# A change to a kernel

A Trainium2 kernel in Tile for eight cores. Each change is traced through the code before it is run; then its result is given, and at the end why.

## The inputs

From the reference program:

~~~python
kernel_name = 'mk_flamingo_gated_d1_seqx_r4_073d47'
~~~

The reference program's inputs, by name, type and shape, before any split over the cores:

~~~text
x: bfloat16 [32, 128, 256]
ctx_1024: bfloat16 [32, 128, 256]
g_xattn: bfloat16 [1]
g_ffn: bfloat16 [1]
L0_xattn_igate_w: bfloat16 [8, 768]
L0_xattn_igate_b: bfloat16 [8]
L0_xattn_fgate_w: bfloat16 [8, 768]
L0_xattn_fgate_b: bfloat16 [8]
L0_xattn_ln_scale: bfloat16 [256]
L0_ffn_wg: bfloat16 [256, 8]
L0_ffn_w1: bfloat16 [8, 256, 1024]
L0_ffn_b1: bfloat16 [8, 1024]
L0_ffn_w2: bfloat16 [8, 1024, 256]
L0_ffn_b2: bfloat16 [8, 256]
~~~

## The kernel

This version passes the check below. Parts that the changes do not touch are left out, as marked.

~~~python
import numpy as np
from concourse import mybir
import concourse.bass as bass
F32 = mybir.dt.float32
BF16 = mybir.dt.bfloat16
U32 = mybir.dt.uint32
I32 = mybir.dt.int32
ALU = mybir.AluOpType
ACT = mybir.ActivationFunctionType
AX = mybir.AxisListType
ET = mybir.EngineType
NB = 4
S = 128
D = 256
NH = 8
DH = 32
E = 8
H = 1024
HC = 8
C = 96
# ... lines 21 to 28 left out
def kernel(tc, ins, outs):
    nc = tc.nc
    x, ctx = ins["x"], ins["ctx_1024"]
    out = outs[0]
    w1, b1, w2, b2 = ins["L0_ffn_w1"], ins["L0_ffn_b1"], ins["L0_ffn_w2"], ins["L0_ffn_b2"]
    wg = ins["L0_ffn_wg"]
    with (
        tc.sbuf_pool(name="const", bufs=1) as cp,
        tc.sbuf_pool(name="work", bufs=2) as wp,
        tc.psum_pool(name="psum", bufs=8) as pp,
        tc.manual_schedule(engines={ET.PE, ET.Activation, ET.DVE, ET.Pool, ET.SP}),
    ):
# ... lines 41 to 67 stand in the diff
            b = cp.tile([128, HC, D], BF16, name=f"w2_{e}")
            nc.sync.dma_start(out=a[:], in_=w1[e].rearrange("(c p) h -> p c h", p=128))
            nc.sync.dma_start(out=b[:], in_=w2[e].rearrange("(c p) d -> p c d", p=128))
            w1_sb.append(a)
            w2_sb.append(b)
        def warm(n, cols=512):
            wt = one([128, 512], F32, "wt")
            for _ in range(n):
                nc.tensor.matmul(wt[:, 0:cols], lhsT=ones_b[:], rhs=ones_w[:, 0:cols], start=True, stop=True)
        ident = cp.tile([128, 128], BF16, name="ident")
        ident_f = cp.tile([128, 128], F32, name="ident_f")
        ones_b = cp.tile([128, 128], BF16, name="ones_b")
        ones_w = cp.tile([128, 512], BF16, name="ones_w")
        maskT = cp.tile([128, 128], BF16, name="maskT")
        ustrict = cp.tile([128, 128], BF16, name="ustrict")
        wpad = cp.tile([128, 7, NB, 64], BF16, name="wpad")
        a_st = cp.tile([128, 128], BF16, name="a_st")
        m_st = cp.tile([128, 128], BF16, name="m_st")
        zeros_f = cp.tile([32, 128], F32, name="zeros_f")
        mean_b = cp.tile([128, 128], BF16, name="mean_b")
        eps5 = cp.tile([128, 1], F32, name="eps5")
# ... lines 89 to 96 stand in the diff
        nc.vector.memset(wpad[:], 0.0)
        nc.vector.memset(eps5[:], 1e-5)
        nc.vector.memset(lnq[:], float(-0.5 * np.log(DH)))
        nc.vector.memset(brow[:], 0.0)
        nc.gpsimd.affine_select(out=ident[:], in_=ident[:], compare_op=ALU.not_equal, fill=1.0,
                                base=0, pattern=[[-1, 128]], channel_multiplier=1)
        nc.gpsimd.tensor_copy(ident_f[:], ident[:])
        nc.gpsimd.affine_select(out=maskT[:], in_=maskT[:], compare_op=ALU.is_ge, fill=MASKED,
                                base=0, pattern=[[1, 128]], channel_multiplier=-1)
        nc.gpsimd.memset(a_st[:], 0.0)
        nc.gpsimd.memset(m_st[:], 0.0)
        nc.gpsimd.memset(zeros_f[:], 0.0)
        sel = cp.tile([128, 32], BF16, name="sel")
        nc.gpsimd.tensor_add(sel[:], ident[:, 0:32], ident[:, 32:64])
        nsel = cp.tile([128, 32], BF16, name="nsel")
        nc.gpsimd.tensor_scalar_mul(nsel[:], sel[:], -1.0)
# ... lines 113 to 119 stand in the diff
        kT = [cp.tile([128, 2, 2, S], BF16, name=f"kT{g}") for g in range(2)]
# ... lines 121 to 147 stand in the diff
            brow[0:1, :].rearrange("p (k b h) -> p k b h", k=2, b=NB),
# ... lines 149 to 171 stand in the diff
                for n, c in enumerate((2, 3, 4, 5)):
# ... lines 173 to 178 stand in the diff
                pair = [one([128, 4, S], F32, "qk") for _ in range(2)]
                tiles += pair
                for i in range(2):
                    for c in range(2):
                        for j2 in range(2):
                            r0 = 32 * (2 * jj + j2)
                            o = pair[j2][:, 2 * i + c, :]
                            nc.tensor.matmul(o, lhsT=kT[g][r0:r0 + 32, c, i, :], rhs=xT[g][r0:r0 + 32, c, i, :],
                                             start=True, stop=False)
                            nc.tensor.matmul(o, lhsT=kT[g][r0:r0 + 32, c, i, :], rhs=nmu[g][r0:r0 + 32, i, :],
                                             start=False, stop=True)
                yield tiles
# ... lines 191 to 234 stand in the diff
        lt_tab = cp.tile([128, 8, 8], F32, name="lt_tab")
        nc.gpsimd.affine_select(out=ustrict[:], in_=ones_b[:], compare_op=ALU.is_gt, fill=0.0,
                                base=0, pattern=[[1, 128]], channel_multiplier=-1)
        nc.gpsimd.iota(iota1[:], pattern=[[1, C]], base=1, channel_multiplier=0,
                       allow_small_or_imprecise_dtypes=True)
        nc.gpsimd.iota(iota8[:], pattern=[[1, E]], base=0, channel_multiplier=0,
                       allow_small_or_imprecise_dtypes=True)
        nc.gpsimd.memset(mhalf[:], -0.5)
# ... lines 243 to 269 stand in the diff
            L = one([128, 4, S], F32, "L")
            nc.tensor.matmul(L[:], lhsT=ident[:], rhs=maskT[:].unsqueeze(1).to_broadcast([128, 4, S]),
# ... lines 272 to 287 stand in the diff
        x2 = cp.tile([128, NB, D], F32, name="x2")
        x2n = cp.tile([128, NB, D], BF16, name="x2n")
        m12 = cp.tile([128, NB, 3, E], BF16, name="m12")
        gk = cp.tile([128, NB, 2], F32, name="gk")
        posm = cp.tile([128, NB, E], BF16, name="posm")
        pos = cp.tile([128, NB, 2, E], F32, name="pos")
        P = [cp.tile([128, 2, E, C], BF16, name=f"P{g}") for g in range(2)]
        xg = [cp.tile([128, 2, E, C], BF16, name=f"xg{g}") for g in range(2)]
        def rstd_pool(mv, name):
            ve = wp.tile([128, 2], F32, name=name + "_ve")
            nc.gpsimd.tensor_scalar_add(ve[:], mv[:, :, 1], 1e-5)
            r = wp.tile([128, 2], F32, name=name)
            nc.gpsimd.tensor_tensor(out=r[:], in0=ve[:], in1=mhalf[:], op=ALU.pow)
            return r
        def rstd_act(mv, name):
            ve = wp.tile([128, 2], F32, name=name + "_ve")
            nc.scalar.activation(ve[:], mv[:, :, 1], ACT.Ln, bias=eps5[:])
            r = wp.tile([128, 2], F32, name=name)
            nc.scalar.activation(r[:], ve[:], ACT.Exp, scale=-0.5)
            return r
        def weigh(g, qks, cT):
            for j in range(4):
                nc.vector.tensor_tensor(out=cT[:, :, j].rearrange("p b c s -> p b (c s)"),
                                        in0=qks[j][:].rearrange("p (b c) s -> p b (c s)", b=2),
                                        in1=dT[g][:, :, j].rearrange("p b c s -> p b (c s)"), op=ALU.mult)
        def weigh_batch(g, i, qks, cT):
            for j in range(4):
                nc.vector.tensor_tensor(out=cT[:, i, j], in0=qks[j][:, 2 * i:2 * i + 2, :], in1=dT[g][:, i, j],
                                        op=ALU.mult)
        def value(g, i, cT):
            hv = one([128, NH, DH + 1], F32, "hv")
            for h in range(NH):
                nc.tensor.matmul(hv[:, h, :], lhsT=cT[:, i, h % 4, h // 4, :], rhs=vaug[:, 2 * g + i, h, :],
                                 start=(h == 0), stop=(h == 7))
            return hv
        def values(g, cT):
            hvs = []
            nr = wp.tile([128, 2, NH, 1], F32, name="nr")
            for i in range(2):
                hvs.append(value(g, i, cT))
                nc.vector.tensor_copy(nr[:, i, :, 0], hvs[i][:, :, DH])
            nc.vector.scalar_tensor_tensor(out=nr[:], in0=nr[:], scalar=-1.0, in1=nr[:], op0=ALU.mult, op1=ALU.max)
            return hvs, nr
        def normalize(g, hvs, nr):
            nc.vector.scalar_tensor_tensor(out=nr[:, :, :, 0], in0=nr[:, :, :, 0], scalar=1e-6,
                                           in1=en[:, 2 * g:2 * g + 2, :], op0=ALU.add, op1=ALU.max)
            nc.vector.reciprocal(nr[:], nr[:])
            hn = wp.tile([128, 2, NH, DH], F32, name="hn")
            for i in range(2):
                nc.vector.tensor_tensor(out=hn[:, i], in0=hvs[i][:, :, 0:DH],
                                        in1=nr[:, i].to_broadcast([128, NH, DH]), op=ALU.mult)
            return hn[:].rearrange("p b h d -> p b (h d)")
        def stats(src, name):
            mv = wp.tile([128, 2, 2], F32, name=name)
            sts = []
            for i in range(2):
                st = wp.tile([128, 6], F32, name=name + "_st")
                nc.vector.bn_stats(st[:], src(i))
                sts.append(st)
            for i in range(2):
                nc.vector.bn_aggr(mv[:, i, :], sts[i][:])
            return mv
        def scaled(hnf, mv):
            t = wp.tile([128, 2, D], F32, name="t")
            for i in range(2):
                nc.vector.scalar_tensor_tensor(out=t[:, i, :], in0=hnf[:, i, :], scalar=mv[:, i, 0:1], in1=lnsg[:],
                                               op0=ALU.subtract, op1=ALU.mult)
            return t
        def residual(g, t, r):
            for i in range(2):
                nc.vector.scalar_tensor_tensor(out=x2[:, 2 * g + i, :], in0=t[:, i, :], scalar=r[:, i:i + 1],
# ... lines 359 to 368 stand in the diff
            x2T = wp.tile([128, 2, 2, 2, 128], BF16, name="x2T")
            for n in range(2):
                xT_ps = one([128, 2, 2, 128], BF16, "xT_ps")
# ... lines 372 to 382 stand in the diff
                for n, (a, b) in enumerate(((0, 0), (0, 1), (1, 0))):
                    for c in range(2):
                        nc.tensor.matmul(lg[:, i, :], lhsT=x2T[:, a, i, c, :], rhs=wgh[:, b, c, :],
                                         start=(n == 0 and c == 0), stop=(n == 2 and c == 1))
            return lg
        def choose(g, lg):
            top = wp.tile([128, 2, 8], F32, name="top")
            idx = wp.tile([128, 2, 8], U32, name="idx")
            for i in range(2):
# ... lines 392 to 419 stand in the diff
            nc.tensor.matmul(pr[:], lhsT=ustrict[:], rhs=mg, start=True, stop=False)
            nc.tensor.matmul(pr[:, 1], lhsT=ones_b[:], rhs=mg[:, 0], start=False, stop=(g == 0))
            if g == 1:
                for n in range(2):
                    nc.tensor.matmul(pr[:, :, 0:2, :], lhsT=ones_b[:],
                                     rhs=m12[:, n:n + 1, 0:2, :].to_broadcast([128, 2, 2, E]),
                                     start=False, stop=(n == 1))
            nc.vector.scalar_tensor_tensor(out=posm[:, 2 * g:2 * g + 2, :], in0=pr[:, :, 2, :], scalar=1.0,
                                           in1=mg[:, :, 2, :], op0=ALU.add, op1=ALU.mult)
# ... lines 429 to 441 stand in the diff
            nc.gpsimd.tensor_tensor(out=dl[:], in0=dl[:], in1=r3[:], op=ALU.mult)
            th = wp.tile([128, 2], F32, name="th")
            nc.scalar.activation(th[:], dl[:], ACT.Tanh, scale=0.5)
# ... lines 445 to 526 stand in the diff
        hTs = {}
        def up(g, e):
            hT = wp.tile([128, HC, C], BF16, tag="hT", name="hT")
            hTs[(g, e)] = hT
            for hf in range(2):
                hps = one([128, 4, C], F32, "hps")
                for k in range(4):
                    hc = hf * 4 + k
                    for c in range(2):
                        nc.tensor.matmul(hps[:, k, :], lhsT=w1_sb[e][:, c, hc * 128:(hc + 1) * 128],
                                         rhs=xg[g][:, c, e, :], start=(c == 0), stop=(c == 1))
                if hf == 1 and (g == 1 or e in (0, 6, 7)):
                    hb = wp.tile([128, 4, C], F32, name="hb")
                    nc.vector.tensor_tensor(
                        out=hb[:], in0=hps[:],
                        in1=b1T[:, e * HC + 4:e * HC + 8].unsqueeze(2).to_broadcast([128, 4, C]), op=ALU.add)
                    nc.scalar.activation(hT[:, 4:8, :], hb[:], ACT.Gelu)
                else:
                    for k in range(4):
                        hc = hf * 4 + k
                        nc.scalar.activation(hT[:, hc, :], hps[:, k, :], ACT.Gelu,
                                             bias=b1T[:, e * HC + hc:e * HC + hc + 1])
        def down(g, e, halves=(0, 1)):
            hT = hTs[(g, e)]
            yp = one([128, len(halves), C], F32, "yp")
            for n, f in enumerate(halves):
# ... lines 553 to 556 left out
            nc.vector.tensor_tensor(out=yT[g][:, h0:h0 + n, e * C:(e + 1) * C], in0=yp[:],
                                    in1=b1T[:, 64 + 2 * e + h0:64 + 2 * e + h0 + n].unsqueeze(2).to_broadcast([128, n, C]),
                                    op=ALU.add)
        def back(g, ks):
            yb = one([128, len(ks), 2, 128], BF16, "yb")
            for n, k in enumerate(ks):
                for f in range(2):
                    nc.tensor.transpose(yb[:, n, f, :], yT[g][:, f, k * 128:(k + 1) * 128], ident[:])
# ... lines 565 to 567 left out
        def leftovers():
            flag = nc.values_load(over[0:1, 0:1], engines=[ET.PE, ET.Activation, ET.DVE, ET.SP, ET.Pool],
                                  min_val=0, max_val=1, skip_runtime_bounds_check_because="the flag is the result of a comparison")
            bank = one([128, 512], F32, "acc")
            accs[0] = bank[:].rearrange("p (i d) -> p i d", i=2)
            with tc.If(flag != 0, preferred_fallthrough_block=False):
                go = cp.tile([128, NB, E], F32, name="go")
                for g in range(2):
                    nc.vector.scalar_tensor_tensor(out=go[:, 2 * g:2 * g + 2], in0=posm[:, 2 * g:2 * g + 2, :],
                                                   scalar=float(C), in1=Gs[g][:], op0=ALU.is_gt, op1=ALU.mult)
                xo = cp.tile([128, 2, NB, 128], BF16, tag="big2", name="xo")
                for c in range(2):
                    for b in range(NB):
                        nc.tensor.matmul(bank[:, b * 128:(b + 1) * 128], lhsT=x2n[:, b, c * 128:(c + 1) * 128],
                                         rhs=ident[:], start=True, stop=True)
                    nc.vector.tensor_copy(xo[:, c], bank[:].rearrange("p (b s) -> p b s", b=NB))
                w1o = cp.tile([128, 2, H], BF16, tag="big3", name="w1o")
                w2o = cp.tile([128, HC, D], BF16, tag="big4", name="w2o")
                b1o = cp.tile([128, HC], F32, name="b1o")
                b2o = cp.tile([128, D], BF16, name="b2o")
                g1o = cp.tile([128, NB, 1], F32, name="g1o")
                ho = [cp.tile([128, 4, NB, 128], BF16, tag=f"big{n}", name=f"ho{n}") for n in range(2)]
                with tc.For_i(0, E, 1) as e:
                    nc.sync.dma_start(out=w1o[:], in_=w1[bass.ds(e, 1)].rearrange("o (c p) h -> p (o c) h", p=128))
                    nc.sync.dma_start(out=w2o[:], in_=w2[bass.ds(e, 1)].rearrange("o (c p) d -> p (o c) d", p=128))
                    nc.vector.tensor_copy(b1o[:], b1T[:, bass.ds(e * HC, HC)])
                    nc.sync.dma_start(out=b2o[:], in_=b2[bass.ds(e, 1)].rearrange("o d -> (o d)").partition_broadcast(128))
                    nc.vector.tensor_copy(g1o[:], go[:, :, bass.ds(e, 1)])
                    for hc in range(HC):
                        ho_ps = bank[:].rearrange("p (b s) -> p b s", b=NB)
# ... lines 598 to 610 left out
        def counts():
# ... lines 612 to 626 left out
            with tc.collective(replica_groups=GROUPS, shared_outs=[cnt_all[:]], sems=1) as cc:
                (recv,) = cc.sems
                inc = cc.remote_dma_broadcast_einops(cnt_all[:], cnt[:], remote_sem=recv, repeat="R p f -> S p R f")
# ... lines 630 to 644 left out
        def gates(g, off):
# ... lines 646 to 650 left out
            nc.gpsimd.tensor_tensor(out=kp[:], in0=kp[:], in1=m12[:, 2 * g:2 * g + 2, 0:2, :], op=ALU.mult)
            nc.gpsimd.tensor_tensor(out=kp[:], in0=kp[:],
                                    in1=gk[:, 2 * g:2 * g + 2, :].unsqueeze(3).to_broadcast([128, 2, 2, E]),
                                    op=ALU.mult)
            nc.gpsimd.tensor_tensor(out=Gs[g][:], in0=kp[:, :, 0, :], in1=kp[:, :, 1, :], op=ALU.add)
        def gated(g, i):
            if True:
                nc.vector.tensor_tensor(out=Gp[g][:, i], in0=P[g][:, i],
                                        in1=Gs[g][:, i, :].unsqueeze(2).to_broadcast([128, E, C]), op=ALU.mult)
        def turn(g):
            for i in range(2):
                pT_ps = one([128, K6, 128], BF16, "pT_ps")
                for k in range(K6):
                    nc.tensor.transpose(pT_ps[:, k, :],
                                        Gp[g][:, i].rearrange("p e c -> p (e c)")[:, k * 128:(k + 1) * 128], ident[:])
                nc.vector.tensor_copy(pgT[g][:, i], pT_ps[:])
                yield
        fin = [cp.tile([128, 2, D], BF16, name=f"fin{g}") for g in range(2)]
        fin_all = [cp.tile([128, 8, 2, D], BF16, name=f"fin_all{g}") for g in range(2)]
        def combine(g, k):
            if k == 0 and g == 1:
                accs[1] = one([128, 2, D], F32, "acc")[:]
# ... lines 673 to 675 left out
        def finish_group(g, pieces):
            fa_ = fin_all[g]
            w = 2 // pieces
            with tc.collective(replica_groups=GROUPS, shared_outs=[fa_[:]], sems=pieces) as cc:
                incs = []
                for n in range(pieces):
                    sl = slice(n * w, (n + 1) * w)
                    nc.vector.tensor_tensor(out=fin[g][:, sl], in0=accs[g][:, sl], in1=x2[:, 2 * g + n * w:2 * g + (n + 1) * w, :],
                                            op=ALU.add)
                    incs.append(cc.remote_dma_broadcast_einops(
                        fa_[:, :, sl].rearrange("p r i d -> p r (i d)"), fin[g][:, sl].rearrange("p i d -> p (i d)"),
                        remote_sem=cc.sems[n], repeat="R p f -> S p R f"))
                for n in range(pieces):
                    sl = slice(n * w, (n + 1) * w)
                    cc.wait_inc(cc.sems[n], incs[n], acquire=[fa_[:, :, sl]])
                    for i in range(n * w, (n + 1) * w):
                        nc.sync.dma_start(out=out[:, :, :].rearrange("(r b) s d -> b s r d", b=NB)[2 * g + i],
                                          in_=fa_[:, :, i, :])
        offs = []
        def side():
            weigh(1, qks1, cT[1])
            yield
            yield
            yield
            hv1, nr1 = values(1, cT[1])
            hnf = normalize(1, hv1, nr1)
            yield
            mv = stats(lambda i: hnf[:, i, :], "mv2")
            r = rstd_pool(mv, "r2")
            yield
            t = scaled(hnf, mv)
            residual(1, t, r)
            yield
            high(2)
            high(3)
            yield
            low(2)
            low(3)
            yield
            yield
            x2T = x2_turn(1)
            mv3 = stats(lambda i: x2[:, 2 + i, :], "mv3")
            r3 = rstd_pool(mv3, "r3")
            yield
            lg = logits(1, x2T)
            top = choose(1, lg)
# ... lines 722 to 749 stand in the diff
                back(0, (2, 3))
            next(s1, None)
            down(0, e)
            next(s1, None)
        up(1, 0)
        for _ in s1:
            pass
        t0, t1 = turn(0), turn(1)
        for e in range(E):
# ... lines 759 to 766 left out
            if e == 3:
                next(t0)
                next(t0)
# ... lines 770 to 774 left out
            if e == 5:
                next(t1)
                next(t1)
# ... lines 778 to 793 left out
~~~

## The check

Each version is built for the chip and then run in the instruction-level simulator with its race detector on. The run must end, and the outputs must be finite and agree with the reference within bounds. A version can fail by a data race, a semaphore race, a deadlock, NaN or inf, wrong values, a read of memory that it has not written, or a refusal by the build. The simulator fills memory that was never written with NaN and refuses most reads of bytes that still belong to an earlier tile. Tile gives a tile its slot at its first write; tiles of one tag take their slots in the order in which the code first writes them, while other ready work may be reordered; a deadlock over slots is found when the kernel is built. The race detector takes semaphore waits and drains, with what follows from them, as order. Queue order serves between TensorE's matmuls and transposes, except in the row-tile case below; on another engine it does not order a compute instruction's write after an earlier compute instruction's read, whatever the distance. It also counts as data races, when nothing orders them, two engines on one PSUM bank and 32-partition quadrant, reads included; two matmuls from different row tiles of one tiling mode into one bank and quadrant; and two Pool instructions in which different Q7 cores both read or both write the same 16 partitions, the cores being counted from each operand's start partition. A wait on an engine's compute instruction covers its earlier compute instructions. Most reads of SBUF or PSUM bytes last written under another tensor's name are refused, padding included.

## Change 1, to the kernel above

~~~diff
--- before.py
+++ after.py
@@ -41,27 +41,28 @@
         def one(shape, dtype, name):
             return pp.tile(shape, dtype, tag="bank", name=name)
         x_sb = [cp.tile([128, 2, D], BF16, name=f"x_sb{g}") for g in range(2)]
-        c_sb = [cp.tile([128, 2, D], BF16, name=f"c_sb{g}") for g in range(2)]
+        c_all = cp.tile([128, NB, D], BF16, name="c_all")
+        c_sb = [c_all[:, 2 * g:2 * g + 2] for g in range(2)]
         gw_nat = cp.tile([16, 3 * D], BF16, name="gw_nat")
         gb_nat = cp.tile([1, 2, NH], BF16, name="gb_nat")
-        for g in range(2):
-            nc.sync.dma_start(out=x_sb[g][:], in_=x[2 * g:2 * g + 2].rearrange("b s d -> s b d"))
-            nc.scalar.dma_start(out=c_sb[g][:], in_=ctx[2 * g:2 * g + 2].rearrange("b s d -> s b d"))
-        nc.sync.dma_start(out=gw_nat[0:8, :], in_=ins["L0_xattn_igate_w"][:, :])
-        nc.sync.dma_start(out=gw_nat[8:16, :], in_=ins["L0_xattn_fgate_w"][:, :])
-        nc.scalar.preload_act_table_set("natural_log_exp_and_others")
         lns_b = cp.tile([128, D], BF16, name="lns_b")
         g_b = cp.tile([128, 2], BF16, name="g_b")
         wg_sb = cp.tile([128, 2, E], BF16, name="wg_sb")
         b12_nat = cp.tile([80, 128], BF16, name="b12_nat")
+        nc.sync.dma_start(out=x_sb[0][:], in_=x[0:2].rearrange("b s d -> s b d"))
+        nc.scalar.dma_start(out=c_all[:], in_=ctx[:, :, :].rearrange("b s d -> s b d"))
+        nc.sync.dma_start(out=x_sb[1][:], in_=x[2:4].rearrange("b s d -> s b d"))
+        nc.scalar.dma_start(out=gw_nat[0:8, :], in_=ins["L0_xattn_igate_w"][:, :])
+        nc.sync.dma_start(out=gw_nat[8:16, :], in_=ins["L0_xattn_fgate_w"][:, :])
+        nc.scalar.preload_act_table_set("natural_log_exp_and_others")
         nc.sync.dma_start(out=gb_nat[:, 0, :], in_=ins["L0_xattn_igate_b"][:].unsqueeze(0))
         nc.sync.dma_start(out=gb_nat[:, 1, :], in_=ins["L0_xattn_fgate_b"][:].unsqueeze(0))
+        nc.sync.dma_start(out=wg_sb[:], in_=wg.rearrange("(c p) e -> p c e", p=128))
+        nc.sync.dma_start(out=b12_nat[0:64, :], in_=b1.rearrange("e (c p) -> (e c) p", p=128))
+        nc.sync.dma_start(out=b12_nat[64:80, :], in_=b2.rearrange("e (c p) -> (e c) p", p=128))
         nc.sync.dma_start(out=g_b[:, 0:1], in_=ins["g_xattn"][:].partition_broadcast(128))
         nc.sync.dma_start(out=g_b[:, 1:2], in_=ins["g_ffn"][:].partition_broadcast(128))
         nc.sync.dma_start(out=lns_b[:], in_=ins["L0_xattn_ln_scale"][:].partition_broadcast(128))
-        nc.sync.dma_start(out=wg_sb[:], in_=wg.rearrange("(c p) e -> p c e", p=128))
-        nc.sync.dma_start(out=b12_nat[0:64, :], in_=b1.rearrange("e (c p) -> (e c) p", p=128))
-        nc.sync.dma_start(out=b12_nat[64:80, :], in_=b2.rearrange("e (c p) -> (e c) p", p=128))
         w1_sb, w2_sb = [], []
         for e in range(E):
             a = cp.tile([128, 2, H], BF16, name=f"w1_{e}")
@@ -89,8 +90,8 @@
         lnq = cp.tile([128, 1], F32, name="lnq")
         brow = cp.tile([128, 64], BF16, name="brow")
         vaug = cp.tile([128, NB, NH, DH + 1], BF16, name="vaug")
+        nc.vector.memset(ones_b[:], 1.0)
         nc.vector.memset(ident[:], 0.0)
-        nc.vector.memset(ones_b[:], 1.0)
         nc.vector.memset(ones_w[:], 0.0)
         nc.vector.memset(maskT[:], 0.0)
         nc.vector.memset(mean_b[:], -1.0 / D)
@@ -113,7 +114,7 @@
         nc.gpsimd.memset(vaug[:, :, :, DH:DH + 1], 1.0)
         for g in range(2):
             nc.gpsimd.tensor_copy(vaug[:, 2 * g:2 * g + 2, :, 0:DH],
-                                  c_sb[g][:].rearrange("p b (h d) -> p b h d", h=NH))
+                                  c_sb[g].rearrange("p b (h d) -> p b h d", h=NH))
         warm(4)
         mv1 = cp.tile([128, NB, 2], F32, name="mv1")
         xT = [cp.tile([128, 2, 2, S], BF16, name=f"xT{g}") for g in range(2)]
@@ -121,27 +122,33 @@
         nmu = [cp.tile([128, 2, S], BF16, name=f"nmu{g}") for g in range(2)]
         tps = [[one([128, 2, 2, S], BF16, f"tp{g}{n}") for n in range(2)] for g in range(2)]
         gwT_ps = one([128, 6, 16], BF16, "gwT_ps")
-        for g in range(2):
-            for n, src in enumerate((x_sb[g], c_sb[g])):
-                for i in range(2):
-                    for c in range(2):
-                        nc.tensor.transpose(tps[g][n][:, c, i, :], src[:, i, c * 128:(c + 1) * 128], ident[:])
+        for g, n in ((0, 0), (0, 1), (1, 1), (1, 0)):
+            src = (x_sb[g], c_sb[g])[n]
+            for i in range(2):
+                for c in range(2):
+                    nc.tensor.transpose(tps[g][n][:, c, i, :], src[:, i, c * 128:(c + 1) * 128], ident[:])
         for c in range(6):
             nc.tensor.transpose(gwT_ps[:, c, :], gw_nat[:, c * 128:(c + 1) * 128], ident[0:16, 0:16])
         sts = [cp.tile([128, 6], F32, name=f"st1_{b}") for b in range(NB)]
-        for b in range(NB):
+        for b in range(3):
             nc.vector.bn_stats(sts[b][:], x_sb[b // 2][:, b % 2, :])
-        for b in range(NB):
-            nc.vector.bn_aggr(mv1[:, b, :], sts[b][:])
         nc.scalar.copy(xT[0][:], tps[0][0][:])
         nc.vector.tensor_copy(kT[0][:], tps[0][1][:])
+        nc.vector.tensor_copy(kT[1][:], tps[1][1][:])
         nc.scalar.copy(xT[1][:], tps[1][0][:])
-        nc.scalar.copy(kT[1][:], tps[1][1][:])
+        nc.vector.bn_stats(sts[3][:], x_sb[1][:, 1, :])
         for b in range(NB):
             nc.vector.tensor_copy(
                 wpad[:, 0:6, b, :].rearrange("p c (k j) -> p c k j", k=2)[:, :, :, b * 8:b * 8 + 8],
                 gwT_ps[:].rearrange("p c (k j) -> p c k j", k=2))
+        for b in range(NB):
+            nc.vector.bn_aggr(mv1[:, b, :], sts[b][:])
         nc.vector.tensor_tensor(out=wpad[:, 6], in0=wpad[:, 0], in1=wpad[:, 1], op=ALU.add)
+        mu_ps = [one([128, 2, S], F32, f"mu_ps{g}") for g in range(2)]
+        for g in range(2):
+            for c in range(2):
+                nc.tensor.matmul(mu_ps[g][:], lhsT=mean_b[:], rhs=xT[g][:, c], start=(c == 0), stop=(c == 1))
+            nc.scalar.copy(nmu[g][:], mu_ps[g][:])
         lnve = cp.tile([128, NB], F32, name="lnve")
         nc.scalar.activation(lnve[:], mv1[:, :, 1], ACT.Ln, bias=eps5[:])
         nc.gpsimd.tensor_copy(
@@ -149,23 +156,9 @@
             gb_nat[:].unsqueeze(2).to_broadcast([1, 2, NB, NH]))
         lnve_b = cp.tile([128, 2, NB, NH], F32, name="lnve_b")
         nc.gpsimd.tensor_copy(lnve_b[:], lnve[:].unsqueeze(1).unsqueeze(3).to_broadcast([128, 2, NB, NH]))
-        mu_ps = [one([128, 2, S], F32, f"mu_ps{g}") for g in range(2)]
-        for g in range(2):
-            for c in range(2):
-                nc.tensor.matmul(mu_ps[g][:], lhsT=mean_b[:], rhs=xT[g][:, c], start=(c == 0), stop=(c == 1))
-            nc.scalar.copy(nmu[g][:], mu_ps[g][:])
         lr_ps = one([64, S], F32, "lr_ps")
         gkv_ps = one([64, S], F32, "gkv_ps")
         gq_ps = one([64, S], F32, "gq_ps")
-        nc.tensor.matmul(lr_ps[:], lhsT=lnve_b[:].rearrange("p k b h -> p (k b h)"), rhs=ident_f[:],
-                         start=True, stop=True)
-        rrow = wp.tile([64, S], F32, name="rrow")
-        nc.scalar.activation(rrow[:], lr_ps[:], ACT.Exp, scale=-0.5)
-        for c in (0, 1, 6):
-            for b in range(NB):
-                src = xT[b // 2][:, c, b % 2, :] if c < 2 else nmu[b // 2][:, b % 2, :]
-                nc.tensor.matmul(gq_ps[:], lhsT=wpad[:, c, b, :], rhs=src,
-                                 start=(b == 0 and c == 0), stop=(b == 3 and c == 6))
         for g in range(2):
             for i in range(2):
                 b = 2 * g + i
@@ -173,6 +166,19 @@
                     nc.tensor.matmul(gkv_ps[:], lhsT=wpad[:, c, b, :], rhs=kT[g][:, c % 2, i, :],
                                      start=(b == 0 and n == 0), stop=False)
         nc.tensor.matmul(gkv_ps[:], lhsT=brow[:], rhs=ones_b[:], start=False, stop=True)
+        for c in (0, 1):
+            for b in range(NB):
+                nc.tensor.matmul(gq_ps[:], lhsT=wpad[:, c, b, :], rhs=xT[b // 2][:, c, b % 2, :],
+                                 start=(b == 0 and c == 0), stop=False)
+        nc.tensor.matmul(lr_ps[:], lhsT=lnve_b[:].rearrange("p k b h -> p (k b h)"), rhs=ident_f[:],
+                         start=True, stop=True)
+        for b in range(NB):
+            nc.tensor.matmul(gq_ps[:], lhsT=wpad[:, 6, b, :], rhs=nmu[b // 2][:, b % 2, :],
+                             start=False, stop=(b == 3))
+        rrow = wp.tile([64, S], F32, name="rrow")
+        nc.scalar.activation(rrow[:], lr_ps[:], ACT.Exp, scale=-0.5)
+        lrh = wp.tile([32, S], F32, name="lrh")
+        nc.scalar.copy(lrh[:], lr_ps[0:32, :])
         def scores(g):
             tiles = []
             for jj in range(2):
@@ -191,44 +197,60 @@
         sc0 = scores(0)
         next(sc0)
         qks0 = next(sc0)
-        warm(10)
+        wgf = cp.tile([128, 2, E], F32, name="wgf")
+        ones_f = cp.tile([128, 128], F32, name="ones_f")
+        nc.gpsimd.memset(ones_f[:], 1.0 / D)
+        nc.gpsimd.tensor_copy(wgf[:], wg_sb[:])
+        wgc = cp.tile([128, 2, E], F32, name="wgc")
+        wgh = cp.tile([128, 2, 2, E], BF16, name="wgh")
+        b1T = cp.tile([128, 80], F32, name="b1T")
+        wgm = one([128, E], F32, "wgm")
+        for c in range(2):
+            nc.tensor.matmul(wgm[:], lhsT=ones_f[:], rhs=wgf[:, c, :], start=(c == 0), stop=(c == 1))
+        b1T_ps = one([128, 80], BF16, "b1T_ps")
+        nc.tensor.transpose(b1T_ps[:], b12_nat[:], ident[0:80, 0:80])
         tg = cp.tile([128, 2], F32, name="tg")
         tgh = cp.tile([128, 2], F32, name="tgh")
         lnsg = cp.tile([128, D], F32, name="lnsg")
+        gt = wp.tile([64, S], F32, name="gt")
+        nc.vector.tensor_tensor(out=gt[:], in0=gq_ps[:], in1=rrow[:], op=ALU.mult)
+        nc.vector.tensor_tensor(out=gt[:], in0=gkv_ps[:], in1=gt[:], op=ALU.add)
+        fa = wp.tile([32, S], F32, name="fa")
+        fm = wp.tile([32, S], F32, name="fm")
+        nc.scalar.activation(fa[:], gt[32:64, :], ACT.Abs)
+        nc.scalar.activation(fa[:], fa[:], ACT.Exp, scale=-1.0)
+        nc.scalar.activation(fa[:], fa[:], ACT.Ln, bias=1.0)
         nc.scalar.activation(tg[:], g_b[:], ACT.Exp, scale=2.0)
+        nc.vector.tensor_scalar(fm[:], gt[32:64, :], 0.0, None, ALU.min)
+        nc.vector.tensor_tensor(out=wgc[:], in0=wgf[:], in1=wgm[:].unsqueeze(1).to_broadcast([128, 2, E]),
+                                op=ALU.subtract)
+        nc.vector.tensor_copy(b1T[:], b1T_ps[:])
+        ncs = wp.tile([32, S], F32, name="ncs")
+        nc.vector.tensor_tensor_scan(out=ncs[:], data0=fa[:], data1=fm[:], initial=0.0,
+                                     op0=ALU.add, op1=ALU.subtract)
+        na = wp.tile([32, S], F32, name="na")
+        nc.vector.scalar_tensor_tensor(out=na[:], in0=ncs[:], scalar=-1.0, in1=gt[0:32, :],
+                                       op0=ALU.mult, op1=ALU.subtract)
+        nc.scalar.copy(a_st[0:32, :], na[:])
+        nc.gpsimd.tensor_tensor(out=a_st[32:64, :], in0=na[:], in1=a_st[0:32, :], op=ALU.subtract)
+        nm = wp.tile([32, S], F32, name="nm")
+        nc.vector.tensor_tensor_scan(out=nm[:], data0=na[:], data1=zeros_f[:], initial=3.0e38,
+                                     op0=ALU.min, op1=ALU.add)
+        mr = wp.tile([32, S], F32, name="mr")
+        nc.vector.scalar_tensor_tensor(out=mr[:], in0=lrh[:], scalar=-0.5, in1=nm[:],
+                                       op0=ALU.mult, op1=ALU.add)
+        nc.vector.tensor_copy(m_st[0:32, :], mr[:])
+        nd = wp.tile([32, S], F32, name="nd")
+        nc.vector.tensor_tensor(out=m_st[32:64, :], in0=mr[:], in1=m_st[0:32, :], op=ALU.subtract)
+        nc.vector.tensor_tensor(out=nd[:], in0=nm[:], in1=ncs[:], op=ALU.add)
         nc.gpsimd.tensor_scalar_add(tg[:], tg[:], 1.0)
         nc.vector.reciprocal(tg[:], tg[:])
         nc.gpsimd.tensor_scalar(tg[:], tg[:], -2.0, 1.0, ALU.mult, ALU.add)
         nc.gpsimd.tensor_scalar_mul(lnsg[:], lns_b[:], tg[:, 0:1])
         nc.gpsimd.tensor_scalar_mul(tgh[:, 0:1], tg[:, 1:2], 0.5)
         nc.gpsimd.tensor_scalar_mul(tgh[:, 1:2], tg[:, 1:2], -0.5)
-        gt = wp.tile([64, S], F32, name="gt")
-        nc.vector.tensor_tensor(out=gt[:], in0=gq_ps[:], in1=rrow[:], op=ALU.mult)
-        nc.vector.tensor_tensor(out=gt[:], in0=gkv_ps[:], in1=gt[:], op=ALU.add)
-        fa = wp.tile([32, S], F32, name="fa")
-        nc.scalar.activation(fa[:], gt[32:64, :], ACT.Abs)
-        nc.scalar.activation(fa[:], fa[:], ACT.Exp, scale=-1.0)
-        nc.scalar.activation(fa[:], fa[:], ACT.Ln, bias=1.0)
-        lf = wp.tile([32, S], F32, name="lf")
-        nc.vector.scalar_tensor_tensor(out=lf[:], in0=gt[32:64, :], scalar=0.0, in1=fa[:],
-                                       op0=ALU.min, op1=ALU.subtract)
-        cs = wp.tile([32, S], F32, name="cs")
-        nc.vector.tensor_tensor_scan(out=cs[:], data0=lf[:], data1=zeros_f[:], initial=0.0,
-                                     op0=ALU.add, op1=ALU.add)
-        na = wp.tile([32, S], F32, name="na")
-        nc.vector.tensor_tensor(out=na[:], in0=cs[:], in1=gt[0:32, :], op=ALU.subtract)
-        nm = wp.tile([32, S], F32, name="nm")
-        nc.vector.tensor_tensor_scan(out=nm[:], data0=na[:], data1=zeros_f[:], initial=3.0e38,
-                                     op0=ALU.min, op1=ALU.add)
-        nc.vector.tensor_copy(a_st[0:32, :], na[:])
-        mr = wp.tile([32, S], F32, name="mr")
-        nc.vector.scalar_tensor_tensor(out=mr[:], in0=lr_ps[0:32, :], scalar=-0.5, in1=nm[:],
-                                       op0=ALU.mult, op1=ALU.add)
-        nc.vector.tensor_tensor(out=a_st[32:64, :], in0=na[:], in1=a_st[0:32, :], op=ALU.subtract)
-        nc.vector.tensor_copy(m_st[0:32, :], mr[:])
-        nd = wp.tile([32, S], F32, name="nd")
-        nc.vector.tensor_tensor(out=m_st[32:64, :], in0=mr[:], in1=m_st[0:32, :], op=ALU.subtract)
-        nc.vector.tensor_tensor(out=nd[:], in0=nm[:], in1=cs[:], op=ALU.subtract)
+        nc.gpsimd.tensor_copy(wgh[:, 0], wgc[:])
+        nc.gpsimd.tensor_tensor(out=wgh[:, 1], in0=wgc[:], in1=wgh[:, 0], op=ALU.subtract)
         iota1 = cp.tile([128, C], BF16, name="iota1")
         iota8 = cp.tile([128, E], F32, name="iota8")
         mhalf = cp.tile([128, 2], F32, name="mhalf")
@@ -243,27 +265,6 @@
         nc.gpsimd.memset(lt_tab[:], 1.0)
         nc.gpsimd.affine_select(out=lt_tab[:], in_=lt_tab[:], compare_op=ALU.is_gt, fill=0.0,
                                 base=0, pattern=[[1, 8], [-1, 8]], channel_multiplier=0)
-        wgf = cp.tile([128, 2, E], F32, name="wgf")
-        ones_f = cp.tile([128, 128], F32, name="ones_f")
-        nc.gpsimd.memset(ones_f[:], 1.0 / D)
-        nc.gpsimd.tensor_copy(wgf[:], wg_sb[:])
-        wgc = cp.tile([128, 2, E], F32, name="wgc")
-        wgh = cp.tile([128, 2, 2, E], BF16, name="wgh")
-        b1T = cp.tile([128, 80], F32, name="b1T")
-        def router_weights_mm():
-            wgm = one([128, E], F32, "wgm")
-            for c in range(2):
-                nc.tensor.matmul(wgm[:], lhsT=ones_f[:], rhs=wgf[:, c, :], start=(c == 0), stop=(c == 1))
-            b1T_ps = one([128, 80], BF16, "b1T_ps")
-            nc.tensor.transpose(b1T_ps[:], b12_nat[:], ident[0:80, 0:80])
-            return wgm, b1T_ps
-        def router_weights(tiles):
-            wgm, b1T_ps = tiles
-            nc.vector.tensor_tensor(out=wgc[:], in0=wgf[:], in1=wgm[:].unsqueeze(1).to_broadcast([128, 2, E]),
-                                    op=ALU.subtract)
-            nc.gpsimd.tensor_copy(wgh[:, 0], wgc[:])
-            nc.gpsimd.tensor_tensor(out=wgh[:, 1], in0=wgc[:], in1=wgh[:, 0], op=ALU.subtract)
-            nc.vector.tensor_copy(b1T[:], b1T_ps[:])
         dT = [cp.tile([128, 2, 4, 2, S], BF16, tag=f"big{g}", name=f"dT{g}") for g in range(2)]
         en = cp.tile([128, NB, NH], F32, name="en")
         def mask():
@@ -272,16 +273,20 @@
                              start=True, stop=False)
             return L
         def decay(g, i, jj, L, act=True):
+            decay_a(g, i, jj, L)
+            decay_m(g, i, jj, L)
+            if act:
+                decay_exp(g, i, jj, L)
+        def decay_a(g, i, jj, L):
             k0 = 16 * g + 8 * i
             cols = nsel[:, k0:k0 + 8].rearrange("p (c j) -> p j c", c=2)[:, 2 * jj:2 * jj + 2, :]
             nc.tensor.matmul(L[:].rearrange("p (j c) s -> p j c s", j=2), lhsT=a_st[:],
                              rhs=cols.unsqueeze(3).to_broadcast([128, 2, 2, S]), start=False, stop=False)
+        def decay_m(g, i, jj, L):
             for n in range(4):
-                k = k0 + 4 * (n % 2) + 2 * jj + n // 2
+                k = 16 * g + 8 * i + 4 * (n % 2) + 2 * jj + n // 2
                 nc.tensor.matmul(L[:, n, :], lhsT=sel[:, k:k + 1].to_broadcast([128, 128]), rhs=m_st[:],
                                  start=False, stop=(n == 3))
-            if act:
-                decay_exp(g, i, jj, L)
         def decay_exp(g, i, jj, L):
             nc.scalar.activation(dT[g][:, i, 2 * jj:2 * jj + 2].rearrange("p j c s -> p (j c s)"),
                                  L[:].rearrange("p n s -> p (n s)"), ACT.Exp, bias=lnq[:])
@@ -359,10 +364,7 @@
                                                in1=x_sb[g][:, i, :], op0=ALU.mult, op1=ALU.add)
         x2h = cp.tile([128, 2, NB, D], BF16, tag="big4", name="x2h")
         def high(b):
-            if b < 2:
-                nc.scalar.copy(x2h[:, 0, b, :], x2[:, b, :])
-            else:
-                nc.gpsimd.tensor_copy(x2h[:, 0, b, :], x2[:, b, :])
+            nc.gpsimd.tensor_copy(x2h[:, 0, b, :], x2[:, b, :])
         def low(b):
             nc.vector.tensor_tensor(out=x2h[:, 1, b, :], in0=x2[:, b, :], in1=x2h[:, 0, b, :], op=ALU.subtract)
         def x2_turn(g):
@@ -372,11 +374,17 @@
                 for i in range(2):
                     for c in range(2):
                         nc.tensor.transpose(xT_ps[:, i, c, :], x2h[:, n, 2 * g + i, c * 128:(c + 1) * 128], ident[:])
-                if n == 0 and g == 0:
-                    nc.scalar.copy(x2T[:, n], xT_ps[:])
-                else:
-                    nc.vector.tensor_copy(x2T[:, n], xT_ps[:])
+                nc.vector.tensor_copy(x2T[:, n], xT_ps[:])
             return x2T
+        x2T0 = cp.tile([128, 2, 2, 2, 128], BF16, name="x2T0")
+        def x2_turn_f(i):
+            ps = one([128, 2, 128], F32, "x2f")
+            for c in range(2):
+                nc.tensor.transpose(ps[:, c, :], x2[:, i, c * 128:(c + 1) * 128], ident_f[:])
+            nc.scalar.copy(x2T0[:, 0, i], ps[:])
+            return ps
+        def low_f(i, ps):
+            nc.vector.tensor_tensor(out=x2T0[:, 1, i], in0=ps[:], in1=x2T0[:, 0, i], op=ALU.subtract)
         def logits(g, x2T):
             lg = one([128, 2, E], F32, "lg")
             for i in range(2):
@@ -392,28 +400,15 @@
                 nc.vector.max(top[:, i, :], lg[:, i, :])
             for i in range(2):
                 nc.vector.max_index(idx[:, i, :], top[:, i, :], lg[:, i, :])
-            idf = wp.tile([128, 2, 2], F32, name="idf")
-            nc.vector.tensor_copy(idf[:], idx[:, :, 0:2])
             mg = m12[:, 2 * g:2 * g + 2]
             nc.vector.tensor_tensor(out=mg[:, :, 0:2, :], in0=iota8[:].unsqueeze(1).unsqueeze(1).to_broadcast([128, 2, 2, E]),
-                                    in1=idf[:].unsqueeze(3).to_broadcast([128, 2, 2, E]), op=ALU.is_equal)
+                                    in1=idx[:, :, 0:2].unsqueeze(3).to_broadcast([128, 2, 2, E]), op=ALU.is_equal)
             nc.vector.tensor_tensor(out=mg[:, :, 2, :], in0=mg[:, :, 0, :], in1=mg[:, :, 1, :], op=ALU.add)
             return top
         def normed(g, mv3, r3):
-            nmr = wp.tile([128, 2], F32, name="nmr")
-            if g == 0:
-                nc.vector.scalar_tensor_tensor(out=nmr[:], in0=mv3[:, :, 0], scalar=-1.0, in1=r3[:],
-                                               op0=ALU.mult, op1=ALU.mult)
-            else:
-                nc.gpsimd.tensor_tensor(out=nmr[:], in0=mv3[:, :, 0], in1=r3[:], op=ALU.mult)
-                nc.gpsimd.tensor_scalar_mul(nmr[:], nmr[:], -1.0)
-            for i in range(2):
-                if g == 0:
-                    nc.scalar.activation(x2n[:, 2 * g + i, :], x2[:, 2 * g + i, :], ACT.Identity,
-                                         scale=r3[:, i:i + 1], bias=nmr[:, i:i + 1])
-                else:
-                    nc.gpsimd.tensor_scalar(x2n[:, 2 * g + i, :], x2[:, 2 * g + i, :], r3[:, i:i + 1],
-                                            nmr[:, i:i + 1], ALU.mult, ALU.add)
+            for i in range(2):
+                nc.gpsimd.tensor_scalar(x2n[:, 2 * g + i, :], x2[:, 2 * g + i, :], mv3[:, i, 0:1], r3[:, i:i + 1],
+                                        ALU.subtract, ALU.mult)
         def places(g):
             pr = one([128, 2, 3, E], F32, "pr")
             mg = m12[:, 2 * g:2 * g + 2]
@@ -429,13 +424,11 @@
             return pr
         def keep_pos(g, pr):
             nc.vector.tensor_copy(pos[:, 2 * g:2 * g + 2], pr[:, :, 0:2, :])
-        def onehot(g, hf):
-            if True:
-                for i in range(2):
-                    nc.vector.tensor_tensor(
-                        out=P[g][:, i, hf * 4:hf * 4 + 4, :], in0=iota1[:].unsqueeze(1).to_broadcast([128, 4, C]),
-                        in1=posm[:, 2 * g + i, hf * 4:hf * 4 + 4].unsqueeze(2).to_broadcast([128, 4, C]),
-                        op=ALU.is_equal)
+        def onehot(g, e0, n):
+            for i in range(2):
+                nc.vector.tensor_tensor(
+                    out=P[g][:, i, e0:e0 + n, :], in0=iota1[:].unsqueeze(1).to_broadcast([128, n, C]),
+                    in1=posm[:, 2 * g + i, e0:e0 + n].unsqueeze(2).to_broadcast([128, n, C]), op=ALU.is_equal)
         def split(g, top, r3):
             dl = wp.tile([128, 2], F32, name="dl")
             nc.gpsimd.tensor_tensor(out=dl[:], in0=top[:, :, 0], in1=top[:, :, 1], op=ALU.subtract)
@@ -445,82 +438,83 @@
             for k in range(2):
                 nc.gpsimd.tensor_scalar(gk[:, 2 * g:2 * g + 2, k], th[:], tgh[:, k:k + 1], tgh[:, 0:1],
                                         ALU.mult, ALU.add)
-        def dispatch(g, hf, c):
-            xp = one([128, 4, C], F32, "xp")
+        def dispatch(g, e0, n, c):
+            xp = one([128, n, C], F32, "xp")
             for i in range(2):
                 nc.tensor.matmul(xp[:], lhsT=x2n[:, 2 * g + i, c * 128:(c + 1) * 128],
-                                 rhs=P[g][:, i, hf * 4:hf * 4 + 4, :], start=(i == 0), stop=(i == 1))
+                                 rhs=P[g][:, i, e0:e0 + n, :], start=(i == 0), stop=(i == 1))
             if c == 0:
-                nc.vector.tensor_copy(xg[g][:, c, hf * 4:hf * 4 + 4, :], xp[:])
+                nc.vector.tensor_copy(xg[g][:, c, e0:e0 + n, :], xp[:])
             else:
-                nc.scalar.copy(xg[g][:, c, hf * 4:hf * 4 + 4, :], xp[:])
+                nc.scalar.copy(xg[g][:, c, e0:e0 + n, :], xp[:])
         cT = [cp.tile([128, 2, 4, 2, S], BF16, tag=f"big{2 + g}", name=f"cT{g}") for g in range(2)]
         Ls = [mask() for _ in range(4)]
+        warm(4)
         hv0, nr0 = [], [wp.tile([128, NH, 1], F32, name=f"nr0_{i}") for i in range(2)]
         hn0 = wp.tile([128, 2, NH, DH], F32, name="hn")
         hnf0 = hn0[:].rearrange("p b h d -> p b (h d)")
         mv0 = wp.tile([128, 2, 2], F32, name="mv2")
-        for i in range(2):
-            for jj in range(2):
-                decay(0, i, jj, Ls[2 * i + jj])
+        t0_ = wp.tile([128, 2, D], F32, name="t")
+        st20 = [wp.tile([128, 6], F32, name=f"st20_{i}") for i in range(2)]
+        todo = [(0, 0), (0, 1), (1, 0), (1, 1)]
+        decay_a(0, 0, 0, Ls[0])
+        decay_a(0, 0, 1, Ls[1])
+        for n, (i, jj) in enumerate(todo):
+            if n >= 2:
+                decay_a(0, i, jj, Ls[n])
+            decay_m(0, i, jj, Ls[n])
+            decay_exp(0, i, jj, Ls[n])
         nd_ps = one([128, 32], F32, "nd_ps")
         nc.tensor.transpose(nd_ps[:], nd[:], ident_f[0:32, 0:32])
         nc.scalar.activation(en[:].rearrange("p b h -> p (b h)"), nd_ps[:], ACT.Exp)
-        for i in range(2):
-            weigh_batch(0, i, qks0, cT[0])
-            decay(1, 0, i, mask())
-            hv0.append(value(0, i, cT[0]))
-            nc.scalar.activation(nr0[i][:, :, 0], hv0[i][:, :, DH], ACT.Abs)
+        late = [mask()]
+        decay(1, 0, 0, late[0], act=False)
+        weigh_batch(0, 0, qks0, cT[0])
+        hv0.append(value(0, 0, cT[0]))
+        nc.scalar.activation(nr0[0][:, :, 0], hv0[0][:, :, DH], ACT.Abs)
+        decay_exp(1, 0, 0, late[0])
+        decay(1, 0, 1, mask())
+        weigh_batch(0, 1, qks0, cT[0])
+        hv0.append(value(0, 1, cT[0]))
+        nc.scalar.activation(nr0[1][:, :, 0], hv0[1][:, :, DH], ACT.Abs)
+        decay(1, 1, 0, mask())
+        decay(1, 1, 1, mask())
         sc1 = scores(1)
-        late = [mask(), mask()]
         next(sc1)
+        qks1 = next(sc1)
         for i in range(2):
             nc.vector.scalar_tensor_tensor(out=nr0[i][:, :, 0], in0=nr0[i][:, :, 0], scalar=1e-6,
                                            in1=en[:, i, :], op0=ALU.add, op1=ALU.max)
             nc.vector.reciprocal(nr0[i][:], nr0[i][:])
             nc.vector.tensor_tensor(out=hn0[:, i], in0=hv0[i][:, :, 0:DH],
                                     in1=nr0[i][:].to_broadcast([128, NH, DH]), op=ALU.mult)
-        st20 = [wp.tile([128, 6], F32, name=f"st20_{i}") for i in range(2)]
-        for i in range(2):
             nc.vector.bn_stats(st20[i][:], hnf0[:, i, :])
-        for i in range(2):
             nc.vector.bn_aggr(mv0[:, i, :], st20[i][:])
+            eng = (nc.gpsimd, nc.vector)[i]
+            eng.scalar_tensor_tensor(out=t0_[:, i, :], in0=hnf0[:, i, :], scalar=mv0[:, i, 0:1], in1=lnsg[:],
+                                     op0=ALU.subtract, op1=ALU.mult)
         r0 = rstd_act(mv0, "r2")
-        decay(1, 1, 0, late[0])
-        decay(1, 1, 1, late[1], act=False)
-        qks1 = next(sc1)
-        wgm_ = router_weights_mm()
-        t0_ = scaled(hnf0, mv0)
         residual(0, t0_, r0)
-        high(0)
-        high(1)
-        router_weights(wgm_)
-        low(0)
-        low(1)
-        warm(4)
         mv30 = wp.tile([128, 2, 2], F32, name="mv3")
         st30 = [wp.tile([128, 6], F32, name=f"st30_{i}") for i in range(2)]
-        nc.vector.bn_stats(st30[0][:], x2[:, 0, :])
-        x2T0 = x2_turn(0)
-        decay_exp(1, 1, 1, late[1])
-        nc.scalar.preload_act_table_set("gelu_and_others")
-        nc.vector.bn_stats(st30[1][:], x2[:, 1, :])
+        xf = [x2_turn_f(i) for i in range(2)]
+        for i in range(2):
+            nc.vector.bn_stats(st30[i][:], x2[:, i, :])
+            low_f(i, xf[i])
         for i in range(2):
             nc.vector.bn_aggr(mv30[:, i, :], st30[i][:])
-        r30 = rstd_pool(mv30, "r3")
-        warm(2)
+        r30 = rstd_act(mv30, "r3")
+        nc.scalar.preload_act_table_set("gelu_and_others")
         lg0 = logits(0, x2T0)
         warm(5)
         top0 = choose(0, lg0)
         normed(0, mv30, r30)
         pr0 = places(0)
-        onehot(0, 0)
-        warm(5)
-        dispatch(0, 0, 0)
-        dispatch(0, 0, 1)
-        onehot(0, 1)
-        keep_pos(0, pr0)
-        split(0, top0, r30)
+        onehot(0, 0, 2)
+        warm(3)
+        dispatch(0, 0, 2, 0)
+        dispatch(0, 0, 2, 1)
+        onehot(0, 2, 2)
         K6 = E * C // 128
         yT = [cp.tile([128, 2, E * C], BF16, name=f"yT{g}") for g in range(2)]
         y = [cp.tile([128, K6, D], BF16, name=f"y{g}") for g in range(2)]
@@ -722,28 +716,33 @@
             normed(1, mv3, r3)
             yield
             pr = places(1)
-            onehot(1, 0)
+            onehot(1, 0, 4)
             split(1, top, r3)
             yield
-            onehot(1, 1)
+            onehot(1, 4, 4)
             yield
             offs.append(counts())
-            dispatch(1, 0, 0)
-            dispatch(1, 0, 1)
-            yield
-            dispatch(1, 1, 0)
-            dispatch(1, 1, 1)
+            dispatch(1, 0, 4, 0)
+            dispatch(1, 0, 4, 1)
+            yield
+            dispatch(1, 4, 4, 0)
+            dispatch(1, 4, 4, 1)
             yield
             keep_pos(1, pr)
             yield
         s1 = side()
         up(0, 0)
-        for hf in (1,):
-            dispatch(0, hf, 0)
-            dispatch(0, hf, 1)
+        dispatch(0, 2, 2, 0)
+        dispatch(0, 2, 2, 1)
+        onehot(0, 4, 4)
+        keep_pos(0, pr0)
+        split(0, top0, r30)
         for e in range(E):
             if e + 1 < E:
                 up(0, e + 1)
+            if e == 1:
+                dispatch(0, 4, 4, 0)
+                dispatch(0, 4, 4, 1)
             if e == 4:
                 back(0, (0, 1))
             if e == 7:
~~~

### Trace

1. The hunks, in diff order.
- Hunk 1: `c_all` replaces two `c_sb` tiles; `c_sb[g]` becomes a view. DMA order and queues change.
- Hunk 2: two `memset` lines swap.
- Hunk 3: `c_sb[g]` loses its `[:]`.
- Hunk 4: transposes go in order (0,0),(0,1),(1,1),(1,0); `kT[1]` moves to Vector; `bn_stats`/`bn_aggr` move; `mu_ps` matmuls move up.
- Hunks 5 and 6: order of `gkv_ps`, `gq_ps`, `lr_ps` changes; `lrh` is added.
- Hunk 7: `warm(10)` goes; the router products `wgm`, `b1T_ps` come here; the gate chain uses `fm`, `ncs`; `a_st[32:64]` moves to Pool.
- Hunks 8 and 9: old router functions go; `decay` splits into `decay_a`, `decay_m`, `decay_exp`.
- Hunks 10 and 11: `high` all on Pool; `x2_turn_f`, `low_f`, `x2T0` added.
- Hunk 12: `idx` (U32) is compared directly; `normed` is rewritten on Pool.
- Hunks 13 and 14: `onehot`/`dispatch` take `(e0, n)`; `warm(4)` is added after the four masks; the order of group 1's decays and scores changes.
- Hunk 15: the calls of `onehot`/`dispatch` in the expert loop change.

2. Input hunk. Does `c_all` hold the bytes every reader wants? The DMA writes all of `c_all[:]` as `b s d -> s b d`, and `c_sb[g]` is `c_all[:, 2g:2g+2]`, so batch 2g+i lies at `src[:, i]`. The transposes and the `vaug` copy read that tile only. `x_sb[0]` and `x_sb[1]` are each fully loaded. This closes.

3. Gate arithmetic. The scan is state = (fa + state) - fm, with fm = min(gt,0), so `ncs` is minus the old `cs`. Then `na` = -ncs - gt[0:32] equals cs - gt, and `nd` = nm + ncs equals nm - cs. The values agree. All Vector SBUF input pairs here (among them `ncs` with `gt[0:32]`, `mr` with `m_st[0:32]`, `lrh` with `nm`) start at partition 0.

4. Pool writes `a_st[32:64, :]` from operands at partition 0. Does it race with the Pool `memset(a_st[:])`, which covers the same partitions with other cores? The Trainium skill's GPSIMD page says consecutive Pool instructions do not order the Q7 cores. The line `nc.scalar.copy(a_st[0:32, :], na[:])` writes over the memset's bytes, so it waits for the memset to complete; the Pool add reads `a_st[0:32, :]`, so it waits for that copy. The memset is thereby ordered first.

5. PSUM slots: all tiles carry `tag="bank"` in a pool of `bufs=8`. First writes up to the gates run: wt, tp00, tp01, tp11, tp10, gwT, mu0, mu1 (eight). wt has no reader and frees itself, so `gkv_ps` takes a slot; tp00 and tp01 free after the copies into `xT[0]` and `kT[0]`, serving `gq_ps` and `lr_ps`. None of those copies waits for a later TensorE instruction. This part closes.

6. Scores of group 0. `scores(0)` makes `pair = [one([128, 4, S], F32, "qk") for _ in range(2)]` for jj = 0 and 1. Each tile is 4·128·4 = 2048 bytes, one bank, so `qks0` holds four banks. Their only readers are in `weigh_batch(0, 0, ...)` and `weigh_batch(0, 1, ...)`, and each of those walks all four j, so none frees before the second call. Live: 4 qk, plus gkv, gq, lr.

7. `wgm` takes the eighth or a freed bank; `b1T_ps` needs one more. `lr_ps` frees after `rrow` and `lrh` on ScalarE, with no TensorE work behind them. `gq_ps` and `gkv_ps` free after the two `gt` operations. `wgm` frees at `wgc`, `b1T_ps` at the `b1T` copy. Once all five are read, four banks remain held, by `qks0`.

8. `Ls = [mask() for _ in range(4)]`: each `mask` writes a [128, 4, S] F32 tile at its matmul with `start=True`. Four qk plus four L make 8 of 8. The L tiles stay live until `decay_exp` reads them, and each still awaits `decay_a` and `decay_m`.

9. The next line is the added `warm(4)`. It calls `wt = one([128, 512], F32, "wt")` and writes it at once with `nc.tensor.matmul`. This is a ninth live tile of the tag. Which slot can free for it?
- A qk slot needs `weigh_batch(0, 1)`, which multiplies by `dT[0]`, written by `decay_exp(0, ...)`, which needs `decay_a`/`decay_m`.
- An L slot needs `decay_exp` on that L, hence `decay_a` and `decay_m` on it.
Every one of those matmuls is written after `warm(4)` on TensorE: `decay_a(0, 0, 0, Ls[0])` is the very next TensorE call.

10. Could the decays pass the warm matmul? The kernel opens `tc.manual_schedule(engines={ET.PE, ET.Activation, ET.DVE, ET.Pool, ET.SP})`, which names TensorE, so its stream follows the code's order. The warm matmul then waits for a slot whose release depends on instructions behind it on the same queue. In the earlier order the masks were followed directly by `decay(0, i, jj, Ls[2 * i + jj])`, and the next new tile, `nd_ps`, came only after the first `decay_exp`; so eight live tiles were enough there. If the order of TensorE were free, the decays could run first, which leaves a smaller possibility of escape.

11. Does an earlier `warm` tile serve again? No: `warm` makes a new tile per call, and the wt of the first call gave its slot to a later tile.

12. The rest, briefly. After the decays, qk 4, `nd_ps`, the late mask and `hv0` fit eight, and group 1's four qk with two hv tiles total six. `x2_turn_f` transposes F32 `x2` with `ident_f` into an F32 tile; `x2T0[:, 0, i]` is [128, 2, 128], and `logits` indexes it as `x2T[:, a, i, c, :]`, which agrees. `low_f` waits for the ScalarE copy through `x2T0[:, 0, i]`, so the two readers of the bank are in order.

13. `choose` compares F32 `iota8` with U32 `idx`; the Vector engine converts integer inputs to fp32, exact for 0 to 7. `normed` gives (x2 - mean)·r3, the same as before. `x2h` for batches 0 and 1 is no longer written, and `x2_turn(1)` reads batches 2 and 3 only.

14. Dispatch. Experts 0–1 are gathered before `up(0, 0)`, 2–3 after it, 4–7 in trip e = 1. `up(0, 1)` in e = 0 reads expert 1, `up(0, 2)` in e = 1 reads 2, and `up(0, 4)` first comes in e = 3. Each slice of `xg[0]` is written first. This closes.

15. Weighing. Values, dtypes and cross-engine order hold in the traced places. The one fault is the slot cycle of steps 8 to 10: eight banks held by `qks0` and `Ls`, and a ninth tile demanded by `warm(4)` ahead of the only instructions that can free one. It does not depend on timing, given TensorE in code order. The forecast is a deadlock over slots, met while the kernel is built.

Verdict before the run: it deadlocks (chance of passing: 12 in 100).

### Result

The version was refused by the build.

~~~text
ValueError: I-571: Engine Pool is invalid for TensorScalarPtr instruction. Must be DVE. A scalar_tensor_tensor runs only on the Vector engine (DVE), and the compiler refuses the program. Use nc.vector.scalar_tensor_tensor
~~~

## Trying a fix

The message refuses a `TensorScalarPtr` instruction on Pool and names `scalar_tensor_tensor` as Vector-only. In the loop over `hn0`, the added `eng = (nc.gpsimd, nc.vector)[i]` yields Pool for i = 0, and the next statement calls `eng.scalar_tensor_tensor`. The other printed calls of this operation already use `nc.vector`. The repair has to put both halves of `t0_` on Vector; splitting one half into two Pool operations would need more lines. The same patch mends the separate build fault of step 9: four `qks0` tiles and four `Ls` tiles hold all eight banks, and `warm(4)` wants a ninth before the decays can release any. Put ahead of the masks, its tile has no reader and can take a bank freed by the gate or router reads.

~~~diff
--- before.py
+++ after.py
@@ -449,6 +449,6 @@
                 nc.scalar.copy(xg[g][:, c, e0:e0 + n, :], xp[:])
         cT = [cp.tile([128, 2, 4, 2, S], BF16, tag=f"big{2 + g}", name=f"cT{g}") for g in range(2)]
+        warm(4)
         Ls = [mask() for _ in range(4)]
-        warm(4)
         hv0, nr0 = [], [wp.tile([128, NH, 1], F32, name=f"nr0_{i}") for i in range(2)]
         hn0 = wp.tile([128, 2, NH, DH], F32, name="hn")
@@ -491,7 +491,6 @@
             nc.vector.bn_stats(st20[i][:], hnf0[:, i, :])
             nc.vector.bn_aggr(mv0[:, i, :], st20[i][:])
-            eng = (nc.gpsimd, nc.vector)[i]
-            eng.scalar_tensor_tensor(out=t0_[:, i, :], in0=hnf0[:, i, :], scalar=mv0[:, i, 0:1], in1=lnsg[:],
-                                     op0=ALU.subtract, op1=ALU.mult)
+            nc.vector.scalar_tensor_tensor(out=t0_[:, i, :], in0=hnf0[:, i, :], scalar=mv0[:, i, 0:1], in1=lnsg[:],
+                                           op0=ALU.subtract, op1=ALU.mult)
         r0 = rstd_act(mv0, "r2")
         residual(0, t0_, r0)
~~~

Both halves of `t0_` now use the engine that the message demands, with the same arithmetic. Before the masks only `qks0` holds banks for long, so the warm tile is released before the four `Ls` make eight. The chief remaining risk is the Pool write of `a_st[32:64]`: cores 0 and 1 write partitions that cores 2 and 3 write in the following Pool add on `tg`, with no wait printed between them. That leaves the chance near even. Chance of passing: 50 in 100.

The patched version passed the check.

The run confirms that the build accepts the version with both halves of `t0_` on Vector; the patched version was not run on a chip. It cures the refusal and gives up the Pool half of that work. "the separate build fault of step 9" is unproven: the build stopped first, and no run tested the `warm(4)` move alone. The detector reported no race on the forecast's `a_st[32:64]` write. "The repair has to put both halves of `t0_` on Vector" was too strong: the first half could also be written for Pool as a subtraction and a multiplication in two instructions, which was not run.

## Why change 1 failed

The rule comes from the message: a `scalar_tensor_tensor` is built only for the Vector engine, whatever its operands. Before the change the same product came from `scaled(hnf0, mv0)`, which uses `nc.vector` for both batches, so no trip of the loop could choose Pool. A slot deadlock, if there was one, would be a separate fault that the refusal left unreported.

On a chip. The build refuses this version, so no program exists and nothing reaches a chip.

The trace in hindsight. No step visited the loop with `eng = (nc.gpsimd, nc.vector)[i]`. Step 1 passes over it, and step 12 goes from group 1's banks straight to `x2_turn_f`, so this instruction was never checked for its engine. The printed code gave a hint: the old `normed` gave Vector one `scalar_tensor_tensor` for g = 0 and Pool two separate instructions for g = 1. That suggests the rule without proving it.

Steps 8 to 10 found a plausible slot cycle. The count of nine stands, and the patched version moves `warm(4)` ahead of the masks, so it lacks this order. The cycle was not the reported failure, and whether it would have deadlocked was not run. Step 15's "The one fault" was too strong.

Step 5's "wt has no reader and frees itself" is borne out by the patched version: there `warm(4)` takes a bank while `qks0` holds four, and the four masks after it still get theirs, so that unread tile gave its bank back.

To carry over. When a change moves an instruction to another engine or chooses its engine by a variable, check every engine that can be chosen for that exact instruction; where a loop index chooses it, expand each trip: `scalar_tensor_tensor` must be on the Vector engine.
